# A change to a kernel

A Trainium2 kernel in raw Bass. Each change is traced through the code before it is run; then its result is given, and at the end why.

## The inputs

From the reference program:

~~~python
kernel_name = 'mk_adaln_d2_jaxref_r8_97a993'
~~~

The reference program's inputs, by name, type and shape:

~~~text
L0_attn_seq: float32 [2, 1024, 128]
L0_attn_g_norm: float32 [128]
L0_attn_W_qkv: float32 [128, 3072]
L0_attn_W_out: float32 [1024, 128]
L0_attn_pm: float32 [2, 16, 16, 64]
L0_ffn_gate_w: float32 [64, 128]
L0_ffn_gate_bias: float32 [64]
L0_ffn_Wg: float32 [64, 88, 128]
L0_ffn_Wu: float32 [64, 88, 128]
L0_ffn_Wd: float32 [64, 128, 88]
L0_ffn_Sg: float32 [176, 128]
L0_ffn_Su: float32 [176, 128]
L0_ffn_Sd: float32 [128, 176]
L0_c: float32 [2, 128]
L0_wmod: float32 [128, 768]
L1_attn_norm_w: float32 [128]
L1_attn_op_w: float32 [128, 128]
L1_attn_op_b: float32 [128]
L1_attn_f_in_w: float32 [514, 64]
L1_attn_f_conv_w: float32 [384, 4]
L1_attn_f_conv_b: float32 [384]
L1_attn_f_dt_bias: float32 [2]
L1_attn_f_A_log: float32 [2]
L1_attn_f_D: float32 [2]
L1_attn_f_gnorm_w: float32 [128]
L1_attn_f_outp_w: float32 [64, 128]
L1_attn_b_in_w: float32 [514, 64]
L1_attn_b_conv_w: float32 [384, 4]
L1_attn_b_conv_b: float32 [384]
L1_attn_b_dt_bias: float32 [2]
L1_attn_b_A_log: float32 [2]
L1_attn_b_D: float32 [2]
L1_attn_b_gnorm_w: float32 [128]
L1_attn_b_outp_w: float32 [64, 128]
L1_ffn_w_router: float32 [128, 16]
L1_ffn_b_router: float32 [16]
L1_ffn_w1: float32 [512, 128]
L1_ffn_b1: float32 [512]
L1_ffn_w2: float32 [128, 512]
L1_ffn_b2: float32 [128]
L1_c: float32 [2, 128]
L1_wmod: float32 [128, 768]
~~~

## The kernel

This version passes the check below. Parts that the changes do not touch are left out, as marked.

~~~python
from contextlib import ExitStack
import numpy as np
import concourse.bass as bass
from concourse import mybir
F32 = mybir.dt.float32
F32R = mybir.dt.float32r
BF16 = mybir.dt.bfloat16
ALU = mybir.AluOpType
ACT = mybir.ActivationFunctionType
AX = mybir.AxisListType
P = 128
BATCH, SEQ = 2, 1024
TOK = BATCH * SEQ
TILES = TOK // P
BLK = 512
BLKS = TOK // BLK
HEADS, DH, SEG, PM = 16, 64, 64, 16
PAIRS = HEADS // 2
KEYS = SEG + PM
ITER = 256
# ... lines 21 to 28 left out
CONVPAD = 6
# ... lines 30 to 34 left out
def alloc(nc, ctx):
    def sb(name, shape, dt=F32):
        return ctx.enter_context(nc.sbuf_tensor(name, shape, dt))
    def ps(name, shape, dt=F32):
        return ctx.enter_context(nc.psum_tensor(name, shape, dt))
    def sem(name):
        return ctx.enter_context(nc.semaphore(name))
    return sb, ps, sem
def stage_modulation(nc, d, g):
    with ExitStack() as ctx:
        sb, ps, sem = alloc(nc, ctx)
        ct = sb("ct", [P, 2, BATCH])
        st = sb("st", [P, 2, BATCH])
        wmod = sb("wmod", [P, 2, 6 * P])
        mag = sb("mag", [P, 2, 2, BATCH])
        sgn = sb("sgn", [P, 2, 2, BATCH])
        mp = ps("mp", [P, 2, 6, BATCH])
        s_c, s_x, s_silu, s_mod, s_dve = sem("m_c"), sem("m_x"), sem("m_silu"), sem("m_mod"), sem("m_dve")
        block = ctx.enter_context(nc.Block())
        @block.sync
        def _(sp):
            sp.dma_start(ct[:, :, :], d["ct"]).then_inc(s_c, 16)
            sp.dma_start(wmod[:, :, :], d["wmod"]).then_inc(s_c, 16)
            sp.dma_start(g.X[:, :], d["xT"]).then_inc(s_x, 16)
# ... lines 59 to 69 left out
        def _(pe):
            pe.wait_ge(s_silu, 1)
            for layer in range(2):
                for v in range(6):
                    mm = nc.tensor.matmul(mp[:, layer, v, :], wmod[:, layer, v * P:(v + 1) * P],
                                          st[:, layer, :], start=True, stop=True)
            mm.then_inc(s_mod, 1)
        @block.vector
        def _(dve):
# ... lines 79 to 85 left out
            for n, v in enumerate((1, 4)):
                nc.vector.tensor_scalar(g.mod[:, :, v, :], g.mod[:, :, v, :], 1.0, None, ALU.add).then_inc(s_dve, 1)
# ... lines 88 to 92 left out
            nc.vector.tensor_scalar(sgn[:, :, :, :], sgn[:, :, :, :], -1.0, None, ALU.add).then_inc(s_dve, 1)
            dve.wait_ge(s_dve, 11)
            nc.vector.tensor_scalar(mag[:, :, :, :], mag[:, :, :, :], 0.25, None, ALU.max).then_inc(s_dve, 1)
            dve.wait_ge(s_dve, 12)
            nc.vector.tensor_tensor(gates, mag[:, :, :, :], sgn[:, :, :, :], ALU.mult).then_inc(s_dve, 1)
def stage_norm(nc, g, tag, layer, half, rms=None, residual=None, loads=(), splits=()):
    norms = 2 if rms else 1
    scale, shift = (1, 0) if half == 0 else (4, 3)
    with ExitStack() as ctx:
        sb, ps, sem = alloc(nc, ctx)
        D, XN, SQ = (sb(tag + n, [P, TOK]) for n in ("D", "XN", "SQ"))
        ST, R = sb(tag + "ST", [P, norms, TILES]), sb(tag + "R", [P, norms, TILES])
        RH, RL = (sb(tag + n, [P, norms, TILES], F32R) for n in ("RH", "RL"))
# ... lines 106 to 119 stand in the diff
        def cols(b):
            return slice(b * BLK, (b + 1) * BLK)
        @block.sync
        def _(sp):
            for dst, src in loads:
                sp.dma_start(dst, src).then_inc(s_load, 16)
            if loads:
                sp.wait_ge(s_load, 16 * len(loads))
        @block.tensor
        def _(pe):
            def mean_square(n, b):
                i = ORDER.index((n, b))
                pe.wait_ge(s_sq, i + 1)
                if i >= 2:
                    pe.wait_ge(s_root, i - 1)
                for t in range(TB):
                    at = slice(b * BLK + t * P, b * BLK + (t + 1) * P)
                    mm = nc.tensor.matmul(ms_ps[:, i % 2, t:t + 1], SQ[:, at], g.mean_col[:, :], start=True, stop=True)
# ... lines 138 to 154 stand in the diff
                if b >= 2:
                    broadcast(0, b - 2)
            for i in range(3, len(ORDER)):
                mean_square(*ORDER[i])
                broadcast(*ORDER[i - 1])
            broadcast(*ORDER[-1])
        @block.scalar
        def _(act):
            nc.scalar.preload_act_table(ACT.Sqrt)
            def root(n, b):
                i = ORDER.index((n, b))
                act.wait_ge(s_ms, i + 1)
                nc.scalar.activation(ST[:, n, TB * b:TB * (b + 1)], ms_ps[:, i % 2, 0:TB], ACT.Sqrt,
# ... lines 168 to 174 stand in the diff
            done = 0
            for i, (n, b) in enumerate(ORDER):
                if n == 0:
                    act.wait_ge(s_cent, b + 1)
                    nc.scalar.activation(SQ[:, cols(b)], d_ps[:, b % 2, :], ACT.Square).then_inc(s_sq, 1)
                else:
                    modulate(b)
                    done += 1
                    act.wait_ge(s_h, b + 1)
                    act.wait_ge(s_ms, ORDER.index((0, b)) + 1)
                    nc.scalar.activation(SQ[:, cols(b)], g.H[:, cols(b)], ACT.Square).then_inc(s_sq, 1)
                if i >= 1:
                    root(*ORDER[i - 1])
                if 4 <= i < 4 + len(splits):
                    if i == 4:
                        act.wait_ge(s_load, 16 * len(loads))
                    raw, high, _ = splits[i - 4]
                    nc.scalar.activation(high, raw, ACT.Copy).then_inc(s_high, 1)
            root(*ORDER[-1])
            for b in range(done, BLKS):
                modulate(b)
        @block.gpsimd
        def _(pool):
            for i, (n, b) in enumerate(ORDER):
                pool.wait_ge(s_inv, 4 * i + 3)
                if i >= 2:
                    pool.wait_ge(s_r, i - 1)
# ... lines 202 to 206 left out
        def _(dve):
            def inverse(n, b):
                i, tiles = ORDER.index((n, b)), slice(TB * b, TB * (b + 1))
                dve.wait_ge(s_root, i + 1)
                nc.vector.reciprocal(R[:, n, tiles], ST[:, n, tiles]).then_inc(s_inv, 1)
                dve.wait_ge(s_inv, 4 * i + 1)
                nc.vector.tensor_copy(RH[:, n, tiles], R[:, n, tiles]).then_inc(s_inv, 1)
                dve.wait_ge(s_inv, 4 * i + 2)
                nc.vector.tensor_tensor(RL[:, n, tiles], R[:, n, tiles], RH[:, n, tiles], ALU.subtract).then_inc(s_inv, 1)
                if i >= 2:
                    dve.wait_ge(s_r, i - 1)
                nc.vector.tensor_tensor(DH[:, i % 2, :].rearrange("p (t k) -> p t k", t=TB),
                                        g.ident[:, :].unsqueeze(1).broadcast_to([P, TB, P]),
                                        RH[:, n, tiles].unsqueeze(2).broadcast_to([P, TB, P]), ALU.mult).then_inc(s_inv, 1)
            def apply(n, b):
# ... lines 222 to 233 stand in the diff
                        for c in range(BLKS):
# ... lines 235 to 241 stand in the diff
                    inverse(*ORDER[i - 1])
                if i >= 2:
                    apply(*ORDER[i - 2])
                if 5 <= i < 5 + len(splits):
                    raw, high, low = splits[i - 5]
                    dve.wait_ge(s_high, i - 4)
                    nc.vector.tensor_tensor(low, raw, high, ALU.subtract)
            inverse(*ORDER[-1])
            for n, b in ORDER[-2:]:
                apply(n, b)
NEIGHBOUR = [i ^ 1 for i in range(32)]
def attention_loads(d, g, sb):
# ... lines 254 to 261 left out
    loads = [(g.Y[:, :], d["wqk"]), (a.wv[:, :], d["wv"]), (a.wo[:, :, :], d["wo"]),
             (a.pmk[:, :, :], d["pmk"]), (a.maskb[:, :], d["maskb"]), (a.identb[:, :], d["identb"])]
    for par in range(2):
        for seg in range(SEGS):
            loads.append((a.V[SEG:KEYS, par, seg, :], d["pmv"]))
    wqk = g.Y[:, :].rearrange("p (a b) -> p a b", b=P)
    halves = [slice(0, PAIRS), slice(PAIRS, 2 * PAIRS)]
    splits = [(a.wv[:, :], a.wvh[:, :], a.wvl[:, :])] + [(wqk[:, h, :], a.wqkh[:, h, :], a.wqkl[:, h, :]) for h in halves]
    return a, loads, splits
def stage_attention(nc, d, g, a):
    with ExitStack() as ctx:
        sb, ps, sem = alloc(nc, ctx)
# ... lines 274 to 276 left out
        T = sb("T", [P, 2, 2, ITER])
# ... lines 278 to 283 left out
        PR = sb("PR", [P, 4, QG, KEYS])
        PT = sb("PT", [KEYS, 4, QG, P])
        OT = sb("OT", [P, 2, PAIRS, ITER])
# ... lines 287 to 291 left out
        s_pm, s_gh, s_gl, s_cs = (sem("a_" + n) for n in ("pm", "gh", "gl", "cs"))
        s_qk, s_rot, s_sin, s_add = (sem("a_" + n) for n in ("qk", "rot", "sin", "add"))
        s_v, s_vev = sem("a_v"), sem("a_vev")
        s_sc, s_mx, s_nm, s_exp, s_sum, s_rc, s_pr = (sem("a_" + n) for n in ("sc", "mx", "nm", "exp", "sum", "rc", "pr"))
        s_tr, s_ptev, s_av, s_oev, s_y, s_yev = (sem("a_" + n) for n in ("tr", "ptev", "av", "oev", "y", "yev"))
# ... lines 297 to 311 left out
        def _(sp):
            def load(n, par):
                src = d["cs"][bass.ds(n, 1), :, :].rearrange("o p n -> (o p) n")
# ... lines 315 to 324 left out
        def _(pe):
            def scores(it, par, u):
# ... lines 327 to 332 left out
                for j in range(QG):
                    for s in range(2):
                        mm = nc.tensor.matmul(
# ... lines 336 to 339 left out
                mm.then_inc(s_sc, 1)
            def transposes(U, u):
# ... lines 342 to 344 left out
                for j in range(QG):
                    mm = nc.tensor.transpose(pt_bank[0:KEYS, u % 2, j, :], PR[:, u % 4, j, :], g.ident[:, :])
                mm.then_inc(s_tr, 1)
            def values(U, u, it, par):
# ... lines 349 to 354 left out
                for j in range(QG):
                    for s in range(2):
                        for odd in range(2):
                            head = 2 * (QG * hh + j) + odd
                            mm = nc.tensor.matmul(o_bank[DH * odd:DH * (odd + 1), j, SEG * s:SEG * (s + 1)],
                                                  V[:, par, 2 * sp_ + s, head * DH:(head + 1) * DH],
                                                  PT[:, (u - 1 + odd) % 4, j, SEG * s:SEG * (s + 1)], start=True, stop=True)
                mm.then_inc(s_av, 1)
            def project_qk(n, par, i):
                if not (isinstance(n, int) and n == 0 and i < 2):
                    pe.wait_ge(s_rot, 2 * (n * ROPES + i - 1))
                for h in range(2):
# ... lines 367 to 369 left out
                    mm = nc.tensor.matmul(out, wqkl[:, c, :], Gh[:, par, :], start=False, stop=True)
                mm.then_inc(s_qk, 1)
# ... lines 372 to 378 left out
            def project_out(it, par, vdone):
                pe.wait_ge(s_oev, (it + 1) * (UNITS // 2))
                pe.wait_ge(s_vev, vdone)
                for hp in range(PAIRS):
                    mm = nc.tensor.matmul(v_bank[:, 0:ITER], wo[:, hp, :], OT[:, par, hp, :],
                                          start=(hp == 0), stop=(hp == PAIRS - 1))
                mm.then_inc(s_y, 1)
# ... lines 386 to 426 left out
        def _(dve):
            def low_block(n, par):
# ... lines 429 to 431 left out
                nc.vector.tensor_tensor(Gl[:, par, :], g.U[:, bass.ds(n * ITER, ITER)], Gh[:, par, :], ALU.subtract).then_inc(s_gl, 1)
# ... lines 433 to 442 left out
            def softmax_a(it, u):
# ... lines 444 to 446 left out
                nc.vector.tensor_reduce(MX[:, u % 2, :], S, AX.X, ALU.max).then_inc(s_mx, 1)
# ... lines 448 to 451 left out
            def softmax_b(it, u):
                U = it * UNITS + u
                dve.wait_ge(s_exp, U + 1)
                nc.vector.tensor_reduce(SM[:, u % 2, :], PR[:, u % 4, :, :], AX.X, ALU.add).then_inc(s_sum, 1)
# ... lines 456 to 481 left out
        def _(pool):
# ... lines 483 to 489 left out
            def add(n, par, i):
# ... lines 491 to 494 left out
                if i % 4 < 2:
                    nc.gpsimd.tensor_tensor(Q[:, par, two, :], T[:, i % 2, :, :], S[:, i % 2, :, :], ALU.add).then_inc(s_add, 1)
                else:
                    nc.gpsimd.tensor_tensor(K[:, par, two, :, 0:SEG], T[:, i % 2, :, :].rearrange("p h (s k) -> p h s k", s=SEGS),
                                            S[:, i % 2, :, :].rearrange("p h (s k) -> p h s k", s=SEGS), ALU.add).then_inc(s_add, 1)
# ... lines 500 to 512 left out
        def _(act):
# ... lines 514 to 523 left out
            def take_pt(U, u, it):
# ... lines 525 to 527 left out
                nc.scalar.activation(PT[:, u % 4, :, :], pt_bank[0:KEYS, u % 2, :, :], ACT.Copy).then_inc(s_ptev, 1)
            def take_v(n, par, v):
# ... lines 530 to 532 left out
                for s in range(2):
                    nc.scalar.activation(V[0:SEG, par, 2 * (v // 2) + s, 512 * (v % 2):512 * (v % 2 + 1)],
                                         v_bank[SEG * s:SEG * (s + 1), :], ACT.Copy).then_inc(s_vev, 1)
            def take_o(U, u, it, par):
# ... lines 537 to 539 left out
                nc.scalar.activation(OT[:, par, QG * hh:QG * (hh + 1), P * sp_:P * (sp_ + 1)], o_bank[:, :, :],
                                     ACT.Copy).then_inc(s_oev, 1)
            def take_y(it):
                act.wait_ge(s_y, it + 3)
                nc.scalar.activation(g.Y[:, bass.ds(it * ITER, ITER)], v_bank[:, 0:ITER], ACT.Copy).then_inc(s_yev, 1)
            def high_block(n, par):
                if not (isinstance(n, int) and n < 2):
                    act.wait_ge(s_v, (n - 1) * (VH // 2))
                nc.scalar.activation(Gh[:, par, :], g.U[:, bass.ds(n * ITER, ITER)], ACT.Copy).then_inc(s_gh, 1)
# ... lines 549 to 579 left out
def stage_route(nc, d, g, r, e):
    with ExitStack() as ctx:
        sb, ps, sem = alloc(nc, ctx)
# ... lines 583 to 591 left out
        SP = sb("SP", [P, TILES, 2, EXPERTS])
        lg = ps("lg", [P, 2, TILES // 2, EXPERTS])
        rt = ps("rt", [P, 2, 4, P])
        s_lg, s_sig, s_v, s_tr, s_ev, s_hh = (sem("r_" + n) for n in ("lg", "sig", "v", "tr", "ev", "hh"))
# ... lines 596 to 601 left out
        def _(pe):
            for t in range(TILES):
                mm = nc.tensor.matmul(lg[:, t // 8, t % 8, :], g.H[:, t * P:(t + 1) * P], gate[:, :], start=True, stop=True)
                if t % 8 == 7:
                    mm.then_inc(s_lg, 1)
            pe.wait_ge(s_v, ROUTE_STEPS)
            for q in range(TILES // 4):
                if q >= 2:
                    pe.wait_ge(s_ev, q - 1)
                for t in range(4):
                    mm = nc.tensor.transpose(rt[:, q % 2, t, :], SP[:, 4 * q + t, :, :], g.ident[:, :])
                mm.then_inc(s_tr, 1)
        @block.gpsimd
        def _(pool):
# ... lines 616 to 619 left out
            for n in range(AHEAD):
                pool.wait_ge(e.s_wh, n + 1)
                nc.gpsimd.tensor_tensor(e.WL[:, n, :, :], e.W[:, n, 0:3, :], e.WH[:, n, 0:3, :], ALU.subtract).then_inc(e.s_wl, 1)
        @block.scalar
        def _(act):
# ... lines 625 to 628 left out
            for b in range(BLKS):
                cols = slice(b * BLK, (b + 1) * BLK)
                nc.scalar.activation(g.Hh[:, cols], g.H[:, cols], ACT.Copy).then_inc(s_hh, 1)
            for n in range(AHEAD):
                act.wait_ge(e.s_ld[n], 16)
                nc.scalar.activation(e.WH[:, n, :, :], e.W[:, n, :, :], ACT.Copy).then_inc(e.s_wh, 1)
            for q in range(TILES // 4):
                act.wait_ge(s_tr, q + 1)
                nc.scalar.activation(g.RT[:, q * BLK:(q + 1) * BLK].rearrange("p (t k) -> p t k", t=4),
                                     rt[:, q % 2, :, :], ACT.Copy).then_inc(s_ev, 1)
        @block.vector
        def _(dve):
# ... lines 641 to 660 left out
            step(nc.vector.scalar_tensor_tensor(out=LOW[:, :, :], in0=EQ[:, :, :], scalar=-BIG, in1=SF[:, :, :],
                                                op0=ALU.mult, op1=ALU.add))
            step(nc.vector.tensor_reduce(per_group(M2), grouped(LOW), AX.X, ALU.max))
            step(nc.vector.tensor_scalar(CNT[:, :, :], CNT[:, :, :], 2.0, -BIG, ALU.is_lt, ALU.mult))
            step(nc.vector.tensor_tensor(CNT[:, :, :], CNT[:, :, :], M1[:, :, :], ALU.add))
            step(nc.vector.tensor_tensor(M2[:, :, :], M2[:, :, :], CNT[:, :, :], ALU.max))
            step(nc.vector.tensor_tensor(GA[:, :, 0:GROUPS], M1[:, :, :], M2[:, :, :], ALU.add))
# ... lines 668 to 673 left out
            step(nc.vector.tensor_scalar(LOW[:, :, :], LOW[:, :, :], 0.0, None, ALU.add))
# ... lines 675 to 680 left out
            step(nc.vector.tensor_reduce(WS[:, :], SF[:, :, :], AX.X, ALU.add))
            step(nc.vector.tensor_scalar(WS[:, :], WS[:, :], 1e-20, None, ALU.add))
# ... lines 683 to 687 left out
            step(nc.vector.tensor_tensor(SP[:, :, 1, :], SF[:, :, :], RH[:, :, :], ALU.subtract))
            assert n == ROUTE_STEPS, n
ROUTE_STEPS = 90
def stage_experts(nc, d, g, e):
# ... lines 692 to 695 left out
    with ExitStack() as ctx:
        sb, ps, sem = alloc(nc, ctx)
        W, WH, WL = e.W, e.WH, e.WL
        zero = sb("zero", [P, BLK], BF16)
        SG, TT = (sb(n, [P, 2, BLK]) for n in ("SG", "TT"))
        HH = sb("HH", [P, 4, BLK])
        HHh, HHl = (sb(n, [P, 4, BLK], F32R) for n in ("HHh", "HHl"))
        g_ps, u_ps, rb_ps, acc = (ps(n, [P, 2, BLK]) for n in ("g_ps", "u_ps", "rb_ps", "acc"))
        s_ld, s_wh, s_wl = e.s_ld, e.s_wh, e.s_wl
        s_z, s_g, s_u, s_rb, s_silu, s_t, s_hh, s_hi, s_lo, s_down, s_out = (
            sem("e_" + n) for n in ("z", "g", "u", "rb", "silu", "t", "hh", "hi", "lo", "down", "out"))
# ... lines 707 to 719 left out
        def cols(half, tb):
            return slice((half * TBS + tb) * BLK, (half * TBS + tb + 1) * BLK)
# ... lines 722 to 727 left out
        def _(sp):
            def body(half, n, k, uses, c):
# ... lines 730 to 732 left out
                sp.dma_start(W[:, k, :, :].rearrange("p a b -> p (a b)"),
                             d["w4"][bass.ds(n - half * CHUNKS, 1), :, :].rearrange("o p n -> (o p) n")).then_inc(s_ld[k], 16)
            runs(sp, body)
        @block.gpsimd
        def _(pool):
            def body(half, n, k, uses, c):
# ... lines 739 to 741 left out
                nc.gpsimd.tensor_tensor(WL[:, k, :, :], W[:, k, 0:3, :], WH[:, k, 0:3, :], ALU.subtract).then_inc(s_wl, 1)
            runs(pool, body)
        @block.tensor
        def _(pe):
# ... lines 746 to 760 left out
            def body(half, n, k, uses, c):
                for tb in range(TBS):
# ... lines 763 to 772 left out
                    three(u_ps[:, tb, :], k, 1, hi, lo, True, True).then_inc(s_u, 1)
# ... lines 774 to 786 left out
        def _(act):
            nc.scalar.preload_act_table(ACT.Silu)
            def round_weights(n, k, uses):
# ... lines 790 to 792 left out
                nc.scalar.activation(WH[:, k, :, :], W[:, k, :, :], ACT.Copy).then_inc(s_wh, 1)
            def high(U, j):
# ... lines 795 to 797 left out
                nc.scalar.activation(HHh[:, j, :], HH[:, j, :], ACT.Copy).then_inc(s_hi, 1)
            def take_sums(half):
                act.wait_ge(s_down, (half + 1) * CHUNKS * TBS)
                for tb in range(TBS):
                    nc.scalar.activation(g.Y[:, cols(half, tb)], acc[:, tb, :], ACT.Copy).then_inc(s_out, 1)
            def body(half, n, k, uses, c):
                for tb in range(TBS):
# ... lines 805 to 809 left out
                    if not early(U, 1):
                        high(U - 1, (j - 1) % 4)
# ... lines 812 to 816 left out
            high(ALL * TBS - 1, 3)
            take_sums(1)
        @block.vector
        def _(dve):
            nc.vector.memset(zero[:, :], 0.0).then_inc(s_z, 1)
            def low(U, j):
# ... lines 823 to 825 left out
                nc.vector.tensor_tensor(HHl[:, j, :], HH[:, j, :], HHh[:, j, :], ALU.subtract).then_inc(s_lo, 1)
            def body(half, n, k, uses, c):
                for tb in range(TBS):
                    U, j = n * TBS + tb, (2 * k + tb) % 4
                    dve.wait_ge(s_silu, U + 1)
                    dve.wait_ge(s_u, U + 1)
                    nc.vector.tensor_tensor(TT[:, tb, :], SG[:, tb, :], u_ps[:, tb, :], ALU.mult).then_inc(s_t, 1)
                    if not early(U, 1):
                        low(U - 1, (j - 1) % 4)
# ... lines 835 to 841 left out
            low(ALL * TBS - 1, 3)
def stage_moe(nc, d, g, r):
    with ExitStack() as ctx:
        sb, _, _ = alloc(nc, ctx)
        g.RT = sb("RT", [P, TOK], F32R)
        g.Hh, g.Hl = sb("Hh", [P, TOK], F32R), sb("Hl", [P, TOK], F32R)
        _, _, sem = alloc(nc, ctx)
        e = Shared()
        e.W = sb("W", [P, RING, 4, P])
        e.WH, e.WL = sb("WH", [P, RING, 4, P], F32R), sb("WL", [P, RING, 3, P], F32R)
        e.s_ld = [sem(f"e_ld{k}") for k in range(RING)]
        e.s_wh, e.s_wl = sem("e_wh"), sem("e_wl")
        stage_route(nc, d, g, r, e)
        stage_experts(nc, d, g, e)
W2 = SEQ + CONVPAD
DIRS = 2
def mamba_loads(d, sb):
# ... lines 859 to 864 stand in the diff
               (m.cb[:, :, :], d["cb"]), (m.dtb[:, :], d["dtb"]), (m.al[:, :], d["alog"]), (m.tri[:, :, :], d["tri"]),
               (m.wp[:, :, :], d["wp"]), (m.op[:, :], d["opT"])]
# ... lines 867 to 881 stand in the diff
        SHIFT = (3, 0)
        FAR = (-2, 2)
        block = ctx.enter_context(nc.Block())
        def blocks(eng, body):
            with eng.Fori(0, BATCH) as b:
                with eng.Fori(0, SEQ // BLK) as h:
                    for j in range(JOBS):
                        body(b, h, j, (b * (SEQ // BLK) + h) * JOBS + j)
        @block.sync
        def _(sp):
            for b in range(BATCH):
                t0 = b * SEQ
                for dst, src in ((U2[0:HD, 0, b, 3:3 + SEQ], g.U[0:HD, t0:t0 + SEQ]),
                                 (U2[HD:P, 0, b, 4:3 + SEQ], g.U[0:HD, t0:t0 + SEQ - 1]),
                                 (U2[0:HD, 1, b, 0:SEQ], g.U[HD:P, t0:t0 + SEQ]),
                                 (U2[HD:P, 1, b, 0:SEQ - 1], g.U[HD:P, t0 + 1:t0 + SEQ])):
                    sp.dma_start(dst, src).then_inc(s_u2, 16)
        @block.gpsimd
        def _(pool):
            nc.gpsimd.memset(U2[0:HD, 0, :, 0:3], 0.0).then_inc(s_pad, 1)
# ... lines 902 to 928 stand in the diff
            for k in range(2):
                for dr in range(DIRS):
                    nc.tensor.matmul(sum_ps[:, k, 2 * dr:2 * dr + 2, :], m.tri[:, 2 * dr + k, :],
                                     m.AA[:, :, 2 * dr:2 * dr + 2].rearrange("p t h -> p h t"), start=True, stop=True)
            nc.tensor.matmul(sum_ps[:, 2, :, :], g.ones[:, :], m.AA[:, :, :].rearrange("p t h -> p h t"),
                             start=True, stop=True).then_inc(s_sum, 1)
# ... lines 935 to 940 stand in the diff
            act.wait_ge(s_v, 4)
            nc.scalar.activation(LN[:, :, :], W1[:, :, :], ACT.Ln).then_inc(s_act, 1)
            nc.scalar.preload_act_table(ACT.Silu)
            def job(b, h, j, J):
                dr, c = j // 4, j % 4
                act.wait_ge(s_job, J + 1)
                at = bass.ds(b * SEQ + h * BLK, BLK)
                if c < 3:
                    nc.scalar.activation(m.XBC[:, dr, c, at], job_ps[:, j % 4, :], ACT.Silu, bias=cb[:, dr, c:c + 1]).then_inc(s_ev, 1)
                else:
                    nc.scalar.activation(m.SZ[:, dr, at], job_ps[:, j % 4, :], ACT.Silu).then_inc(s_ev, 1)
            blocks(act, job)
            act.wait_ge(s_sum, 1)
            nc.scalar.activation(m.EX[:, :, :, :], sum_ps[:, :, :, :], ACT.Exp).then_inc(s_act, 1)
        @block.vector
        def _(dve):
            n = 0
            def step(ins):
                nonlocal n
                ins.then_inc(s_v, 1)
                n += 1
                dve.wait_ge(s_v, n)
            for dr in range(DIRS):
# ... lines 964 to 969 stand in the diff
            step(nc.vector.tensor_tensor(NV[:, :, :], NV[:, :, :], VV[:, :, :], ALU.min))
            dve.wait_ge(s_act, 2)
            step(nc.vector.tensor_scalar(W1[:, :, :], E[:, :, :], 1.0, None, ALU.add))
            step(nc.vector.tensor_scalar(DD[:, :, :], W1[:, :, :], -1.0, None, ALU.add))
            step(nc.vector.tensor_scalar(IZ[:, :, :], DD[:, :, :], 0.0, None, ALU.is_equal))
            step(nc.vector.tensor_tensor(DD[:, :, :], DD[:, :, :], IZ[:, :, :], ALU.add))
            step(nc.vector.reciprocal(DD[:, :, :], DD[:, :, :]))
            dve.wait_ge(s_act, 3)
            step(nc.vector.tensor_tensor(LN[:, :, :], LN[:, :, :], IZ[:, :, :], ALU.add))
            step(nc.vector.tensor_tensor(LN[:, :, :], LN[:, :, :], E[:, :, :], ALU.mult))
            step(nc.vector.tensor_tensor(LN[:, :, :], LN[:, :, :], DD[:, :, :], ALU.mult))
            step(nc.vector.scalar_tensor_tensor(out=m.DT[:, :, :], in0=VV[:, :, :], scalar=0.0, in1=LN[:, :, :],
                                                op0=ALU.max, op1=ALU.add))
# ... lines 983 to 986 left out
def stage_mamba_scan(nc, g, m):
    SEQS, STEPS = DIRS * BATCH, SEQ // P
    with ExitStack() as ctx:
        sb, ps, sem = alloc(nc, ctx)
# ... lines 991 to 1003 left out
        (s_z, s_cp, s_ar, s_t, s_d, s_ed, s_bt, s_gm, s_dx, s_ds, s_mt, s_y, s_y1, s_y2, s_h1, s_h2, s_yt, s_yev) = (
            sem("s_" + n) for n in ("z", "cp", "ar", "t", "d", "ed", "bt", "gm", "dx", "ds", "mt", "y", "y1", "y2", "h1",
# ... lines 1006 to 1009 left out
        def tile(i, q):
            dr, b = q // BATCH, q % BATCH
            return i + b * STEPS if dr == 0 else i * -1 + (b * STEPS + STEPS - 1)
        def at(i, q, n=P):
            return bass.ds(tile(i, q) * n, n)
# ... lines 1015 to 1026 left out
        def heads(i, q, kind):
            dr = q // BATCH
            return m.EX[:, kind, 2 * dr:2 * dr + 2, bass.ds(tile(i, q), 1)].broadcast_to([P, 2, HD])
        LAST = (STEPS - 1, SEQS - 1)
        @block.scalar
        def _(act):
            nc.scalar.preload_act_table(ACT.Exp)
            def copy(i, q, U):
                if not early(U, SEQS):
                    act.wait_ge(s_y, U - (SEQS - 1))
                nc.scalar.activation(CP[:, q, :, :], m.XBC[:, q // BATCH, :, at(i, q)], ACT.Copy).then_inc(s_cp, 1)
            def body(i, q, U):
# ... lines 1039 to 1043 left out
                act.wait_ge(s_d, U + 1)
# ... lines 1045 to 1048 left out
                nc.scalar.activation(BT[:, q, :], d_ps[:, q % 2, 2, :], ACT.Copy).then_inc(s_bt, 1)
            def take_y(i, q, U):
                act.wait_ge(s_yt, U + 1)
                nc.scalar.activation(m.YB[:, q // BATCH, at(i, q)], yt_ps[:, q % 2, 0, :], ACT.Copy).then_inc(s_yev, 1)
# ... lines 1053 to 1058 left out
        def _(pool):
            def decays(i, q, U):
                dr = q // BATCH
                if not early(U):
                    pool.wait_ge(s_d, U - 1)
                shape = [P, 2, P]
                nc.gpsimd.tensor_tensor(AR[:, q % 2, :, :], m.tri[:, 2 * dr, :].unsqueeze(1).broadcast_to(shape),
                                        m.AA[:, bass.ds(tile(i, q), 1), 2 * dr:2 * dr + 2].rearrange("p o h -> p h o")
# ... lines 1067 to 1082 left out
        def _(pe):
            def phase1(i, q, U):
                dr, k = q // BATCH, q % 2
# ... lines 1086 to 1093 left out
                nc.tensor.matmul(d_ps[:, k, 0:2, :], m.tri[:, 2 * dr + 1, :], AR[:, k, :, :], start=True, stop=True)
                nc.tensor.transpose(d_ps[:, k, 2, :], CP[:, q, 1, :], g.ident[:, :]).then_inc(s_d, 1)
# ... lines 1096 to 1128 left out
        def _(dve):
            nc.vector.memset(HST[:, :, :, :], 0.0).then_inc(s_z, 1)
            def body(i, q, U):
                dr, k = q // BATCH, q % 2
                dve.wait_ge(s_t, U + 1)
                nc.vector.tensor_tensor(GM[:, k, :], t_ps[:, k, 1, :], m.tri[:, 2 * dr, :], ALU.mult).then_inc(s_gm, 1)
# ... lines 1135 to 1137 left out
                nc.vector.tensor_tensor(DX[:, k, :, :], t_ps[:, k, 0, :].rearrange("p (h c) -> p h c", h=2),
                                        m.DT[:, bass.ds(tile(i, q), 1), 2 * dr:2 * dr + 2].rearrange("p o h -> p h o")
# ... lines 1140 to 1146 left out
            def result(i, q, U):
# ... lines 1148 to 1154 left out
                nc.vector.tensor_tensor(YT[:, k, :, :], two(0), YT[:, k, :, :], ALU.add).then_inc(s_y2, 1)
                dve.wait_ge(s_h1, U + 1)
                nc.vector.tensor_tensor(HST[:, q, :, :], two(2), HD1[:, k, :, :], ALU.add).then_inc(s_h2, 1)
# ... lines 1158 to 1160 left out
def stage_mamba_output(nc, g, m):
    with ExitStack() as ctx:
        sb, ps, sem = alloc(nc, ctx)
        wp, op = m.wp, m.op
        YG = sb("YG", [P, DIRS, TOK])
        SQ = sb("oSQ", [P, 2, BLK])
        CAT = sb("CAT", [P, 2, BLK])
        ms_ps, r_ps = ps("oms", [P, 2, BLK]), ps("or", [P, 2, BLK])
        cat_ps, o_ps = ps("cat_ps", [P, 2, BLK]), ps("oo_ps", [P, 2, BLK])
        s_dl = sem("o_dl")
        s_g1, s_g2, s_sq, s_ms, s_st, s_r, s_b, s_yn, s_cat, s_cc, s_o, s_out = (
            sem("o_" + n) for n in ("g1", "g2", "sq", "ms", "st", "r", "b", "yn", "cat", "cc", "o", "out"))
# ... lines 1173 to 1176 left out
        DH, DL = sb("oDH", [P, 2, TB, P], F32R), sb("oDL", [P, 2, TB, P], F32R)
        GN, DS = (g.vec["gn_f"], g.vec["gn_b"]), (g.vec["D_f"], g.vec["D_b"])
        def cols(n):
            return slice((n // 2) * BLK, (n // 2 + 1) * BLK)
# ... lines 1181 to 1187 left out
        def _(pe):
            def mean_square(n):
# ... lines 1190 to 1192 left out
                for t in range(TB):
                    mm = nc.tensor.matmul(ms_ps[:, n % 2, t:t + 1], SQ[:, n % 2, t * P:(t + 1) * P], g.mean_col[:, :],
                                          start=True, stop=True)
                mm.then_inc(s_ms, 1)
            def broadcast(n):
                if n >= 2:
                    pe.wait_ge(s_yn, n - 1)
                pe.wait_ge(s_r, 4 * (n + 1))
                nc.tensor.matmul(r_ps[:, n % 2, :], g.onesr[:, :], DH[:, n % 2, :, :], start=True, stop=False)
                pe.wait_ge(s_dl, n + 1)
                nc.tensor.matmul(r_ps[:, n % 2, :], g.onesr[:, :], DL[:, n % 2, :, :], start=False, stop=True).then_inc(s_b, 1)
            def project(n):
                blk, dr = n // 2, n % 2
# ... lines 1206 to 1219 left out
        def _(act):
# ... lines 1221 to 1226 left out
            def root(n):
                act.wait_ge(s_ms, n + 1)
                nc.scalar.activation(ST[:, n, :], ms_ps[:, n % 2, 0:TB], ACT.Sqrt, bias=g.eps5).then_inc(s_st, 1)
            def take_cat(n):
                blk = n // 2
                if n % 2:
# ... lines 1233 to 1235 left out
                    nc.scalar.activation(CAT[:, blk % 2, :], cat_ps[:, blk % 2, :], ACT.Copy).then_inc(s_cc, 1)
            steps((square, 0), (root, 1), (take_cat, 3))
        @block.gpsimd
        def _(pool):
            def gate(n):
                dr = n % 2
                pool.wait_ge(s_g1, n + 1)
                nc.gpsimd.tensor_tensor(YG[:, dr, cols(n)], YG[:, dr, cols(n)], m.SZ[:, dr, cols(n)], ALU.mult).then_inc(s_g2, 1)
            def diagonal(n):
                pool.wait_ge(s_r, 4 * n + 3)
# ... lines 1246 to 1251 left out
        def _(dve):
            def skip(n):
                dr = n % 2
                nc.vector.scalar_tensor_tensor(out=YG[:, dr, cols(n)], in0=m.XBC[:, dr, 0, cols(n)], scalar=DS[dr],
                                               in1=m.YB[:, dr, cols(n)], op0=ALU.mult, op1=ALU.add).then_inc(s_g1, 1)
            def inverse(n):
                dve.wait_ge(s_st, n + 1)
                nc.vector.reciprocal(R[:, n, :], ST[:, n, :]).then_inc(s_r, 1)
                dve.wait_ge(s_r, 4 * n + 1)
                nc.vector.tensor_copy(RH[:, n, :], R[:, n, :]).then_inc(s_r, 1)
                dve.wait_ge(s_r, 4 * n + 2)
                nc.vector.tensor_tensor(RL[:, n, :], R[:, n, :], RH[:, n, :], ALU.subtract).then_inc(s_r, 1)
                if n >= 2:
                    dve.wait_ge(s_b, n - 1)
                nc.vector.tensor_tensor(DH[:, n % 2, :, :], g.ident[:, :].unsqueeze(1).broadcast_to([P, TB, P]),
                                        RH[:, n, :].unsqueeze(2).broadcast_to([P, TB, P]), ALU.mult).then_inc(s_r, 1)
            def normalise(n):
# ... lines 1269 to 1271 left out
                nc.vector.scalar_tensor_tensor(out=y, in0=y, scalar=GN[n % 2], in1=r_ps[:, n % 2, :],
                                               op0=ALU.mult, op1=ALU.mult).then_inc(s_yn, 1)
            def finish(n):
                blk = n // 2
                if n % 2:
                    dve.wait_ge(s_o, blk + 1)
                    nc.vector.scalar_tensor_tensor(out=g.Y[:, cols(n)], in0=o_ps[:, blk % 2, :], scalar=g.vec["op_b"],
                                                   in1=g.H[:, cols(n)], op0=ALU.add, op1=ALU.add).then_inc(s_out, 1)
            steps((skip, 0), (inverse, 2), (normalise, 3), (finish, 5))
def stage_mamba(nc, g, m):
    with ExitStack() as ctx:
        sb, _, _ = alloc(nc, ctx)
        m.XBC, m.SZ = sb("XBC", [P, DIRS, 3, TOK]), sb("SZ", [P, DIRS, TOK])
        m.DT, m.AA, m.EX = sb("DT", [P, TILES, 4]), sb("AA", [P, TILES, 4]), sb("EX", [P, 3, 4, TILES])
        stage_mamba_project(nc, g, m)
        with ExitStack() as inner:
            m.YB = inner.enter_context(nc.sbuf_tensor("YB", [P, DIRS, TOK], F32))
# ... lines 1289 to 1297 left out
def stage_ffn(nc, g, f, out):
    CH = HID1 // P
    with ExitStack() as ctx:
        sb, ps, sem = alloc(nc, ctx)
# ... lines 1302 to 1304 left out
        PA, PR = sb("PA", [P, TILES, BLOCKS16 + FTOP]), sb("fPR", [P, TILES, BLOCKS16 + FTOP])
        T8, MK = sb("fT8", [P, TILES, 8]), sb("MK", shape, BF16)
        MKT = sb("MKT", [BLOCKS16, TOK], BF16)
        HR = sb("HR", [P, CH, TOK])
        lg = ps("flg", [P, 512])
        mt_ps = ps("mt_ps", [BLOCKS16, 8, P], BF16)
        h_ps, mb_ps, y_ps = ps("fh", [P, 2, BLK]), ps("fmb", [P, 2, BLK]), ps("fy", [P, 2, BLK])
        s_lg, s_v, s_exp, s_mt, s_mev, s_h, s_hr, s_mb, s_hm, s_y, s_yb, s_x, s_out = (
            sem("f_" + n) for n in ("lg", "v", "exp", "mt", "mev", "h", "hr", "mb", "hm", "y", "yb", "x", "out"))
        JOBS = BLKS * CH
        def cols(b):
            return slice(b * BLK, (b + 1) * BLK)
        block = ctx.enter_context(nc.Block())
        @block.sync
        def _(sp):
            for b in range(BLKS):
                sp.wait_ge(s_x, b + 1)
                sp.dma_start(out[:, cols(b)], g.X[:, cols(b)]).then_inc(s_out, 16)
            sp.wait_ge(s_out, 16 * BLKS)
        @block.tensor
        def _(pe):
            for t in range(TILES):
                mm = nc.tensor.matmul(lg[:, t * BLOCKS16:(t + 1) * BLOCKS16], g.H[:, t * P:(t + 1) * P], wr[:, :],
                                      start=True, stop=True)
            mm.then_inc(s_lg, 1)
            for J in range(JOBS):
                if J >= 2:
                    pe.wait_ge(s_hr, J - 1)
                nc.tensor.matmul(h_ps[:, J % 2, :], w1[:, (J % CH) * P:(J % CH + 1) * P], g.H[:, cols(J // CH)],
                                 start=True, stop=True).then_inc(s_h, 1)
            pe.wait_ge(s_v, FFN_STEPS)
            for half in range(2):
                if half:
                    pe.wait_ge(s_mev, 1)
                for t in range(8):
                    mm = nc.tensor.transpose(mt_ps[:, t, :], MK[:, 8 * half + t, :], identb[:, :])
                mm.then_inc(s_mt, 1)
            for J in range(JOBS + 1):
# ... lines 1343 to 1348 left out
                if J >= 1:
# ... lines 1350 to 1354 left out
                    mm = nc.tensor.matmul(y_ps[:, b % 2, :], w2[:, c, :], HR[:, c, cols(b)], start=(c == 0), stop=(c == CH - 1))
                    if c == CH - 1:
                        mm.then_inc(s_y, 1)
        @block.scalar
        def _(act):
            nc.scalar.preload_act_table(ACT.Exp)
            for J in range(JOBS):
# ... lines 1362 to 1364 left out
                act.wait_ge(s_h, J + 1)
                nc.scalar.activation(HR[:, J % CH, cols(J // CH)], h_ps[:, J % 2, :], ACT.Relu,
                                     bias=b1[:, J % CH:J % CH + 1]).then_inc(s_hr, 1)
            for half in range(2):
                act.wait_ge(s_mt, half + 1)
                nc.scalar.activation(MKT[:, half * SEQ:(half + 1) * SEQ].rearrange("e (t k) -> e t k", t=8),
                                     mt_ps[:, :, :], ACT.Copy).then_inc(s_mev, 1)
            for b in range(BLKS):
                act.wait_ge(s_y, b + 1)
                nc.scalar.activation(g.Y[:, cols(b)], y_ps[:, b % 2, :], ACT.Identity, bias=g.vec["b2"]).then_inc(s_yb, 1)
        @block.vector
        def _(dve):
# ... lines 1377 to 1385 left out
            step(nc.vector.tensor_tensor(V[:, :, :], lg[:, 0:TILES * BLOCKS16].rearrange("p (t e) -> p t e", t=TILES),
                                         br[:, :].unsqueeze(1).broadcast_to(shape), ALU.add))
            step(nc.vector.tensor_reduce(MX[:, :], V[:, :, :], AX.X, ALU.max))
            step(nc.vector.tensor_tensor(V[:, :, :], V[:, :, :], over(MX), ALU.subtract))
# ... lines 1390 to 1393 left out
            step(nc.vector.tensor_reduce(SM[:, :], V[:, :, :], AX.X, ALU.add))
# ... lines 1395 to 1402 left out
            for J in range(JOBS):
                at = HR[:, J % CH, cols(J // CH)]
                dve.wait_ge(s_mb, J + 1)
                dve.wait_ge(s_hr, J + 1)
                nc.vector.tensor_tensor(at, at, mb_ps[:, J % 2, :], ALU.mult).then_inc(s_hm, 1)
            for b in range(BLKS):
                batch = b * BLK // SEQ
                dve.wait_ge(s_yb, b + 1)
                nc.vector.scalar_tensor_tensor(out=g.X[:, cols(b)], in0=g.Y[:, cols(b)],
                                               scalar=g.mod[:, 1, 5, batch:batch + 1], in1=g.X[:, cols(b)],
                                               op0=ALU.mult, op1=ALU.add).then_inc(s_x, 1)
FFN_STEPS = 43
VECS = ("g_norm", "norm_w", "op_b", "b2", "gn_f", "gn_b", "D_f", "D_b")
def program(nc, d, out):
    with ExitStack() as ctx:
        sb, _, _ = alloc(nc, ctx)
        g = Shared()
        g.X, g.H, g.U, g.Y = (sb(n, [P, TOK]) for n in ("X", "H", "U", "Y"))
        g.mod, g.vecs = sb("mod", [P, 2, 6, BATCH]), sb("vecs", [P, len(VECS)])
        g.ident, g.center, g.ones = (sb(n, [P, P]) for n in ("ident", "center", "ones"))
        g.onesr = sb("onesr", [P, P], F32R)
        g.mean_col, g.eps = sb("mean_col", [P, 1]), sb("eps", [P, 2])
        g.eps5, g.eps_machine = g.eps[:, 0:1], g.eps[:, 1:2]
        g.vec = {n: g.vecs[:, i:i + 1] for i, n in enumerate(VECS)}
        stage_modulation(nc, d, g)
        with ExitStack() as scope:
            a, loads, splits = attention_loads(d, g, alloc(nc, scope)[0])
            stage_norm(nc, g, "n0", 0, 0, rms=(g.vec["g_norm"], g.eps_machine), loads=loads, splits=splits)
            stage_attention(nc, d, g, a)
        with ExitStack() as scope:
            r, loads = route_loads(d, alloc(nc, scope)[0])
            stage_norm(nc, g, "n1", 0, 1, residual=(0, 2), loads=loads)
# ... lines 1435 to 1441 stand in the diff
            stage_norm(nc, g, "n3", 1, 1, residual=(1, 2), loads=loads)
            stage_ffn(nc, g, f, out)
def constants():
    def bits(a):
        return np.ascontiguousarray((np.ascontiguousarray(a, np.float32).view(np.uint32) >> 16).astype(np.uint16))
    inv = (1.0 / np.float32(10000.0) ** (np.arange(0, DH, 2, dtype=np.float32) / np.float32(DH))).astype(np.float32)
    ang = np.repeat(np.arange(SEQ, dtype=np.float32)[:, None] * inv, 2, axis=-1)
    sign = np.where(np.arange(DH) % 2 == 0, np.float32(-1), np.float32(1))
    cs = np.stack([np.cos(ang), np.sin(ang) * sign])
    cs = np.tile(cs.transpose(2, 1, 0), (2, BATCH, 1))
# ... lines 1452 to 1466 left out
def layouts(x, sel):
# ... lines 1468 to 1494 left out
    L["wz"] = np.stack([np.concatenate([m[:, 0:P], np.zeros((HD, P), m.dtype)]) for m in inw], 1)
    wdt = np.zeros((P, 4), np.float32)
    wdt[0:HD, 0:2], wdt[HD:P, 2:4] = inw[0][:, 4 * P:], inw[1][:, 4 * P:]
    L["wdt"] = wdt
    cw = [a[f"L1_attn_{k}_conv_w"].T for k in dirs]
    L["cw"] = np.stack([np.stack([np.repeat(m[[3 - 2 * q, 2 - 2 * q]], HD, axis=0) for q in range(2)], 1) for m in cw], 1)
    L["cb"] = np.stack([a[f"L1_attn_{k}_conv_b"].reshape(3, P).T for k in dirs], 1)
    L["dtb"] = np.broadcast_to(np.concatenate([a[f"L1_attn_{k}_dt_bias"] for k in dirs]), (P, 4))
# ... lines 1503 to 1511 left out
def kernel(**inputs):
# ... lines 1513 to 1523 left out
    return np.ascontiguousarray(r.results[0]["out_xT"].T).reshape(BATCH, SEQ, P)
~~~

## The check

Each version is built for the chip and then run in the instruction-level simulator with its race detector on. The run must end, and the outputs must be finite and agree with the reference within bounds. A version can fail by a data race, a semaphore race, a deadlock, NaN or inf, wrong values, a read of memory that it has not written, or a refusal by the build. The simulator fills memory that was never written with NaN and refuses most reads of bytes that still belong to an earlier tile.

## Change 1, to the kernel above

~~~diff
--- before.py
+++ after.py
@@ -106,14 +106,13 @@
         DH, DL = (sb(tag + n, [P, 2, BLK], F32R) for n in ("DH", "DL"))
         d_ps, ms_ps, r_ps = (ps(tag + n, [P, 2, BLK]) for n in ("d_ps", "ms_ps", "r_ps"))
         s_cent, s_d, s_sq, s_ms, s_root, s_inv = (sem(tag + n) for n in ("cent", "d", "sq", "ms", "root", "inv"))
-        s_r, s_xn, s_h = (sem(tag + n) for n in ("r", "xn", "h"))
+        s_r, s_ap, s_h = (sem(tag + n) for n in ("r", "ap", "h"))
         s_dl = sem(tag + "dl")
-        s_u = sem(tag + "u") if rms else None
-        s_res = sem(tag + "res") if residual else None
         s_load = sem(tag + "load") if loads else None
         s_high = sem(tag + "high") if splits else None
         block = ctx.enter_context(nc.Block())
         TB = BLK // P
+        RES = BLKS if residual else 0
         ORDER = [(0, b) for b in range(BLKS)]
         if rms:
             ORDER = [(0, 0), (0, 1), (0, 2), (0, 3), (1, 0), (1, 1), (1, 2), (1, 3)]
@@ -138,17 +137,17 @@
                 mm.then_inc(s_ms, 1)
             def broadcast(n, b):
                 i = ORDER.index((n, b))
-                for m, c in ORDER[max(i - 2, 0):max(i - 1, 0)]:
-                    pe.wait_ge(s_xn if m == 0 else s_u, c + 1)
+                if i >= 2:
+                    pe.wait_ge(s_ap, i - 1)
                 pe.wait_ge(s_inv, 4 * (i + 1))
                 nc.tensor.matmul(r_ps[:, i % 2, :], g.onesr[:, :], DH[:, i % 2, :], start=True, stop=False)
                 pe.wait_ge(s_dl, i + 1)
                 nc.tensor.matmul(r_ps[:, i % 2, :], g.onesr[:, :], DL[:, i % 2, :], start=False, stop=True).then_inc(s_r, 1)
             for b in range(BLKS):
                 if residual:
-                    pe.wait_ge(s_res, b + 1)
+                    pe.wait_ge(s_d, b + 1)
                 if b >= 2:
-                    pe.wait_ge(s_d, b - 1)
+                    pe.wait_ge(s_d, RES + b - 1)
                 nc.tensor.matmul(d_ps[:, b % 2, :], g.center[:, :], g.X[:, cols(b)], start=True, stop=True).then_inc(s_cent, 1)
                 if b >= 1:
                     mean_square(0, b - 1)
@@ -168,7 +167,7 @@
                                      bias=(rms[1] if n else g.eps5)).then_inc(s_root, 1)
             def modulate(b):
                 batch = b * BLK // SEQ
-                act.wait_ge(s_xn, b + 1)
+                act.wait_ge(s_ap, b + 1)
                 nc.scalar.activation(g.H[:, cols(b)], XN[:, cols(b)], ACT.Identity,
                                      scale=g.mod[:, layer, scale, batch:batch + 1],
                                      bias=g.mod[:, layer, shift, batch:batch + 1]).then_inc(s_h, 1)
@@ -222,12 +221,12 @@
                 i = ORDER.index((n, b))
                 dve.wait_ge(s_r, i + 1)
                 if n == 0:
-                    dve.wait_ge(s_d, b + 1)
-                    nc.vector.tensor_tensor(XN[:, cols(b)], D[:, cols(b)], r_ps[:, i % 2, :], ALU.mult).then_inc(s_xn, 1)
+                    dve.wait_ge(s_d, RES + b + 1)
+                    nc.vector.tensor_tensor(XN[:, cols(b)], D[:, cols(b)], r_ps[:, i % 2, :], ALU.mult).then_inc(s_ap, 1)
                 else:
                     dve.wait_ge(s_h, b + 1)
                     nc.vector.scalar_tensor_tensor(out=g.U[:, cols(b)], in0=g.H[:, cols(b)], scalar=rms[0],
-                                                   in1=r_ps[:, i % 2, :], op0=ALU.mult, op1=ALU.mult).then_inc(s_u, 1)
+                                                   in1=r_ps[:, i % 2, :], op0=ALU.mult, op1=ALU.mult).then_inc(s_ap, 1)
             for i, (n, b) in enumerate(ORDER):
                 if n == 0:
                     if residual and b == 0:
@@ -235,7 +234,7 @@
                             batch = c * BLK // SEQ
                             nc.vector.scalar_tensor_tensor(out=g.X[:, cols(c)], in0=g.Y[:, cols(c)],
                                                            scalar=g.mod[:, residual[0], residual[1], batch:batch + 1],
-                                                           in1=g.X[:, cols(c)], op0=ALU.mult, op1=ALU.add).then_inc(s_res, 1)
+                                                           in1=g.X[:, cols(c)], op0=ALU.mult, op1=ALU.add).then_inc(s_d, 1)
                     dve.wait_ge(s_sq, ORDER.index((0, b)) + 1)
                     nc.vector.tensor_copy(D[:, cols(b)], d_ps[:, b % 2, :]).then_inc(s_d, 1)
                 if i >= 1:
@@ -859,6 +858,7 @@
     m = Shared()
     m.wx, m.cw = sb("wx", [P, DIRS, 3 * P]), sb("cw", [P, DIRS, 2, 3 * P])
     m.wz, m.wdt = sb("wz", [P, DIRS, P]), sb("wdt", [P, 4])
+    m.wzh, m.wzl = (sb(n, [P, DIRS, P], F32R) for n in ("wzh", "wzl"))
     m.cb, m.dtb, m.al = sb("cb", [P, DIRS, 3]), sb("dtb", [P, 4]), sb("al", [P, 4])
     m.tri, m.wp, m.op = sb("tri", [P, 4, P]), sb("wp", [P, DIRS, HD]), sb("op", [P, P])
     return m, [(m.wx[:, :, :], d["wxbc"]), (m.cw[:, :, :, :], d["cw"]), (m.wz[:, :, :], d["wz"]), (m.wdt[:, :], d["wdt"]),
@@ -867,15 +867,18 @@
 def stage_mamba_project(nc, g, m):
     with ExitStack() as ctx:
         sb, ps, sem = alloc(nc, ctx)
-        U2 = sb("U2", [P, DIRS, BATCH, W2])
+        U2h, U2l = (sb(n, [P, DIRS, BATCH, W2], F32R) for n in ("U2h", "U2l"))
+        U2 = U2l[:, :, :, :].bitcast(F32)
+        wch, wcl = (sb(n, [P, DIRS, 2, 3 * P], F32R) for n in ("wch", "wcl"))
         wc = sb("wc", [P, DIRS, 2, 3 * P])
-        wx, cw, wz, wdt, cb, dtb, al = m.wx, m.cw, m.wz, m.wdt, m.cb, m.dtb, m.al
+        wx, cw, wdt, cb, dtb, al = m.wx, m.cw, m.wdt, m.cb, m.dtb, m.al
         A = sb("A", [P, 4])
         shape = [P, TILES, 4]
         VV, NV, E, W1, DD, IZ, LN = (sb(n, shape) for n in ("VV", "NV", "E", "W1", "DD", "IZ", "LN"))
         job_ps = ps("job_ps", [P, 4, BLK])
         dt_ps = ps("dt_ps", shape)
         sum_ps = ps("sum_ps", [P, 3, 4, TILES])
+        s_u2h, s_u2l, s_wch, s_wcl = (sem("p_" + n) for n in ("u2h", "u2l", "wch", "wcl"))
         s_u2, s_pad, s_wc, s_dt, s_v, s_act, s_job, s_ev, s_sum = (
             sem("p_" + n) for n in ("u2", "pad", "wc", "dt", "v", "act", "job", "ev", "sum"))
         JOBS = 4 * DIRS
@@ -902,27 +905,28 @@
             nc.gpsimd.memset(U2[HD:P, 0, :, 0:4], 0.0).then_inc(s_pad, 1)
             nc.gpsimd.memset(U2[0:HD, 1, :, SEQ:W2], 0.0).then_inc(s_pad, 1)
             nc.gpsimd.memset(U2[HD:P, 1, :, SEQ - 1:W2], 0.0).then_inc(s_pad, 1)
+            pool.wait_ge(s_pad, 4)
+            nc.gpsimd.memset(U2[:, 0, :, 3 + SEQ:W2], 0.0).then_inc(s_pad, 1)
         @block.tensor
         def _(pe):
             for t in range(TILES):
                 mm = nc.tensor.matmul(dt_ps[:, t, :], g.U[:, t * P:(t + 1) * P], wdt[:, :], start=True, stop=True)
             mm.then_inc(s_dt, 1)
-            pe.wait_ge(s_pad, 4)
-            pe.wait_ge(s_u2, 128)
-            pe.wait_ge(s_wc, 1)
+            pe.wait_ge(s_wcl, 1)
+            pe.wait_ge(s_u2l, DIRS * BATCH)
             def job(b, h, j, J):
                 dr, c = j // 4, j % 4
                 pe.wait_ge(s_ev, J + 1)
                 base = dr * BATCH * W2 + SHIFT[dr]
-                flat = U2[:, :, :, :].rearrange("p a b c -> p (a b c)")
-                if c < 3:
-                    for q in range(2):
-                        mm = nc.tensor.matmul(job_ps[:, j % 4, :], wc[:, dr, q, c * P:(c + 1) * P],
-                                              flat[:, bass.ds(b * W2 + h * BLK + (base + q * FAR[dr]), BLK)],
-                                              start=(q == 0), stop=(q == 1))
-                else:
-                    mm = nc.tensor.matmul(job_ps[:, j % 4, :], wz[:, dr, :],
-                                          flat[:, bass.ds(b * W2 + h * BLK + base, BLK)], start=True, stop=True)
+                high, low = (t[:, :, :, :].rearrange("p a b c -> p (a b c)") for t in (U2h, U2l))
+                pairs = 2 if c < 3 else 1
+                for q in range(pairs):
+                    wh, wl = ((wch[:, dr, q, c * P:(c + 1) * P], wcl[:, dr, q, c * P:(c + 1) * P]) if c < 3 else
+                              (m.wzh[:, dr, :], m.wzl[:, dr, :]))
+                    at = bass.ds(b * W2 + h * BLK + (base + q * FAR[dr]), BLK)
+                    nc.tensor.matmul(job_ps[:, j % 4, :], wh, high[:, at], start=(q == 0), stop=False)
+                    nc.tensor.matmul(job_ps[:, j % 4, :], wh, low[:, at], start=False, stop=False)
+                    mm = nc.tensor.matmul(job_ps[:, j % 4, :], wl, high[:, at], start=False, stop=(q == pairs - 1))
                 mm.then_inc(s_job, 1)
             blocks(pe, job)
             pe.wait_ge(s_v, PROJECT_STEPS)
@@ -935,6 +939,13 @@
         @block.scalar
         def _(act):
             act.sem_inc(s_ev, 4)
+            act.wait_ge(s_wc, 1)
+            nc.scalar.activation(wch[:, :, :, :], wc[:, :, :, :], ACT.Copy).then_inc(s_wch, 1)
+            act.wait_ge(s_pad, 5)
+            act.wait_ge(s_u2, 128)
+            for dr in range(DIRS):
+                for b in range(BATCH):
+                    nc.scalar.activation(U2h[:, dr, b, :], U2[:, dr, b, :], ACT.Copy).then_inc(s_u2h, 1)
             nc.scalar.activation(A[:, :], al[:, :], ACT.Exp).then_inc(s_act, 1)
             act.wait_ge(s_v, 3)
             nc.scalar.activation(E[:, :, :], NV[:, :, :], ACT.Exp).then_inc(s_act, 1)
@@ -964,6 +975,12 @@
                 mm = nc.vector.tensor_tensor(wc[:, dr, :, :], cw[:, dr, :, :],
                                              wx[:, dr, :].unsqueeze(1).broadcast_to([P, 2, 3 * P]), ALU.mult)
             mm.then_inc(s_wc, 1)
+            dve.wait_ge(s_wch, 1)
+            nc.vector.tensor_tensor(wcl[:, :, :, :], wc[:, :, :, :], wch[:, :, :, :], ALU.subtract).then_inc(s_wcl, 1)
+            for dr in range(DIRS):
+                for b in range(BATCH):
+                    dve.wait_ge(s_u2h, dr * BATCH + b + 1)
+                    nc.vector.tensor_tensor(U2l[:, dr, b, :], U2[:, dr, b, :], U2h[:, dr, b, :], ALU.subtract).then_inc(s_u2l, 1)
             dve.wait_ge(s_dt, 1)
             step(nc.vector.tensor_tensor(VV[:, :, :], dt_ps[:, :, :], dtb[:, :].unsqueeze(1).broadcast_to(shape), ALU.add))
             step(nc.vector.tensor_scalar(NV[:, :, :], VV[:, :, :], -1.0, None, ALU.mult))
@@ -1435,7 +1452,8 @@
             stage_moe(nc, d, g, r)
         with ExitStack() as scope:
             m, loads = mamba_loads(d, alloc(nc, scope)[0])
-            stage_norm(nc, g, "n2", 1, 0, rms=(g.vec["norm_w"], g.eps5), residual=(0, 5), loads=loads)
+            stage_norm(nc, g, "n2", 1, 0, rms=(g.vec["norm_w"], g.eps5), residual=(0, 5), loads=loads,
+                       splits=[(m.wz[:, :, :], m.wzh[:, :, :], m.wzl[:, :, :])])
             stage_mamba(nc, g, m)
         with ExitStack() as scope:
             f, loads = ffn_loads(d, alloc(nc, scope)[0])
~~~

### Trace

1. The diff, hunk by hunk.
- stage_norm semaphores: `s_xn` and `s_u` merge into `s_ap`; `s_res` goes; `RES = BLKS if residual else 0`.
- `broadcast` waits `s_ap >= i - 1`; centring waits use `s_d`.
- `modulate` waits `s_ap >= b + 1`.
- `apply`: waits `s_d >= RES + b + 1`, both forms increment `s_ap`.
- The residual op increments `s_d`.
- mamba_loads: new F32R `wzh`, `wzl`.
- stage_mamba_project: F32R `U2h`, `U2l`, `wch`, `wcl`; `U2` becomes an F32 bitcast of `U2l`; four new semaphores.
- GpSimd: a fifth memset. PE: new waits, three F32R matmuls per pair.
- ScalarE: copies into `wch`, `U2h`. VectorE: subtracts into `wcl`, `U2l`.
- program: n2 gets one split for `wz`.

2. `s_ap`. BLKS = 2048/512 = 4. VectorE runs `apply(*ORDER[i - 2])` and then the last two, so apply of index j is increment j+1. Old broadcast at i waited for the apply of ORDER[i-2]; that is count i-1. i=2: 1; i=5: ORDER[3], 4; i=7: ORDER[5]=(1,1), 6. All match the new wait. `modulate(b)`: the n=0 entries are indices 0..3 in both ORDER forms, so count b+1 is XN block b. Only VectorE increments, a strict FIFO by the Trainium skill, PSUM page, so the counts keep their meaning.

3. `s_d` with a residual. At i=0 VectorE issues four residual ops, counts 1..4, before any D copy; copies take 5..8. PE b=0 waits 1, b=3 waits 4: X block b is final. The bank wait at b=2 is 4+1 = 5, the copy of block 0 out of `d_ps[:, 0]`; b=3 waits 6. `apply` b=0 waits 5, b=3 waits 8. Without a residual RES=0 and the values are the old ones. Can PE stall? b=2 needs copy 0, which needs `s_sq >= 1`, from `s_cent >= 1`, from b=0. The chain is unchanged.

4. Semaphore count. n2 loses `u` and `res` and gains `high`; the project stage gains four, 13 in all. The allocator's limit is not printed; the scan stage names 18 and attention more than 23, so a per-stage limit is not reached.

5. The `wz` split in n2. ORDER has 8 entries. ScalarE at i=4 waits `s_load >= 16 * len(loads)`, copies `raw` to `wzh`, increments `s_high`. VectorE at i=5 waits `s_high >= 1` and writes `wzl`. Shapes are all [128, 2, 128]. The subtract has no increment; its reader is in a later block, and the block exit code is not printed. Six VectorE-waited steps follow it in the same stage (`inverse` waits on `s_inv`), on a FIFO engine.

6. Coverage of `U2`. W2 = 1030. The new copy reads `U2[:, dr, b, :]` whole, so every column needs a writer.
- dr 0, partitions 0:HD: memset 0:3, DMA 3:1027, new memset 1027:1030.
- dr 0, HD:P: memset 0:4, DMA 4:1027, new memset 1027:1030.
- dr 1, 0:HD: DMA 0:1024, memset 1024:1030. HD:P: DMA 0:1023, memset 1023:1030.
No gap, and no memset overlaps a DMA range. The fifth memset follows `pool.wait_ge(s_pad, 4)`.

7. Order around `U2h`, `U2l`. ScalarE waits `s_pad >= 5` and `s_u2 >= 128`; 8 DMAs × 16 = 128, the full count. It copies (0,0),(0,1),(1,0),(1,1), counts 1..4. VectorE waits `dr * BATCH + b + 1` = 1,2,3,4 before overwriting the same slice. In-place subtract has exact overlap of out and in0. ScalarE's next read is a different slice. PE waits `s_u2l >= 4`; through `s_u2h` this also orders `U2h`.

8. `wc` chain. `s_wc` sits on the last of two `wc` writes. ScalarE waits it, writes `wch`, `s_wch` = 1. VectorE waits `s_wch >= 1`, which also orders its own read of `wc` after its writes, and writes `wcl`. PE waits `s_wcl >= 1`. Cycle? VectorE waits on ScalarE (`s_wch`, `s_u2h`), ScalarE on `s_wc`, pool and DMAs, then `s_v >= 3`, which needs `s_dt`, incremented before PE's new waits. `s_ev` is raised by 4 first. No cycle forms. The new VectorE ops bypass `step`, so PROJECT_STEPS and the `s_v` counts stand.

9. Matmuls. j=0, q=0, b=h=0: offset 3; q=1: 1. Last: dr 1, base 2060, b=1,h=1,q=1: 1030+512+2060+2 = 3604, end 4116 ≤ 4120. `start` only on the first matmul, one bank per j%4, N=512, output from partition 0. Both operands are F32R tensors. Sum: wh·high + wh·low + wl·high, only wl·low dropped, second order. The Trainium skill does not say how float32r rounds.

10. SBUF space, per partition, at the project stage. Program scope: X,H,U,Y 32768; mod 96; vecs 32; ident, center, ones, onesr 2048; mean_col, eps 12: 34956. Mamba loads, HD = 64: wx 3072, cw 6144, wz/wzh/wzl 3072, wdt 16, cb 24, dtb 16, al 16, tri 2048, wp 512, op 512: 15432. stage_mamba: XBC 2·3·2048·4 = 49152, SZ 16384, DT 256, AA 256, EX 768: 66816. Project: U2h, U2l 2×16480 = 32960; wch, wcl, wc 18432; A 16; seven × 256 = 1792: 53200. Total 170404 B, about 166 KiB, against about 208 KiB usable by the Trainium skill, SBUF page. The scan and output stages carry 2 KiB more from `wzh`, `wzl`; their allocations are partly left out.

11. Operand legality of `U2`. It is an F32 view of an F32R tensor. Who writes `U2l` and under what type? Eight SP DMAs and five GpSimd memsets write through the F32 view; source `g.U` is F32, so source and destination dtype agree and the DMA is a plain copy, not a cast. The Trainium skill, DMA page, says a float32r destination always casts and a cast is GpSimd-only; the view is what avoids that on SP, provided the check goes by the view's dtype. A second question: the F32R matmul reads a tensor that also has F32-typed writers. Every byte PE reads was last written by the VectorE subtract with F32R output, over the full slice. Whether the build traces the last writer or all writers of the tensor, the Trainium skill does not say. This stays open. VectorE's two SBUF inputs both start at partition 0.

12. Neighbours. ScalarE: `activation(A, al, Exp)` after the copies touches none of their bytes. VectorE: the VV step follows `s_dt` and shares nothing with `U2l`. The removed PE waits on `s_pad`, `s_u2`, `s_wc` are all implied by steps 7 and 8.

13. Weighing. No printed line yields a race, a cycle, an unwritten read or an overflow. The riskiest new access is the in-place overwrite of `U2l` through its F32 alias, ordered by `dve.wait_ge(s_u2h, dr * BATCH + b + 1)` and read after `pe.wait_ge(s_u2l, DIRS * BATCH)`. The remaining risk is a build refusal over F32-typed writes into a tensor consumed as F32R, possible but not shown by the code. The forecast is a pass, with moderate confidence.

Verdict before the run: it passes the check (chance of passing: 62 in 100).

### Result

The version passed the check.

## Why change 1 passed

A near version read memory that it had not written, or went out of bounds:

~~~text
RuntimeError: Attempt to read data for sbuf tensor U2l (id: 121) accessed memory that's potentially conflicting with
  - K (line 37, 
~~~

From that version to this one:

~~~diff
--- before.py
+++ after.py
@@ -906,4 +906,6 @@
             nc.gpsimd.memset(U2[0:HD, 1, :, SEQ:W2], 0.0).then_inc(s_pad, 1)
             nc.gpsimd.memset(U2[HD:P, 1, :, SEQ - 1:W2], 0.0).then_inc(s_pad, 1)
+            pool.wait_ge(s_pad, 4)
+            nc.gpsimd.memset(U2[:, 0, :, 3 + SEQ:W2], 0.0).then_inc(s_pad, 1)
         @block.tensor
         def _(pe):
@@ -940,5 +942,5 @@
             act.wait_ge(s_wc, 1)
             nc.scalar.activation(wch[:, :, :, :], wc[:, :, :, :], ACT.Copy).then_inc(s_wch, 1)
-            act.wait_ge(s_pad, 4)
+            act.wait_ge(s_pad, 5)
             act.wait_ge(s_u2, 128)
             for dr in range(DIRS):
~~~

The change adds whole-row reads of `U2`, which before only the PE read, through windows. ScalarE now copies `U2[:, dr, b, :]` into `U2h`, and VectorE subtracts over the same slice: all W2 = 1030 columns. For dr 0 the DMAs stop at column 3 + SEQ = 1027 and the old memsets cover only 0:3 and 0:4, so 1027:1030 had no writer. In the earlier passing kernel that gap did no harm: the dr 0 matmuls read at `SHIFT` 3 and at 1, ending at most at 3 + 512 + 512 = 1027.

The rule comes from the message and the check: most reads of bytes not yet written under the tensor's name are refused. The near version lacks `nc.gpsimd.memset(U2[:, 0, :, 3 + SEQ:W2], 0.0)`, and its run stops on a read of `U2l`, the tensor under the `U2` view, conflicting with `K`, an attention-stage tile. The message names no instruction; the reader is likely the ScalarE copy at dr 0, b 0. `act.wait_ge(s_pad, 5)` orders the copy after all five memsets.

On a chip the stale columns would likely reach no matmul (not run).

The trace in hindsight. Step 6 decided it: the coverage table lists "new memset 1027:1030" as the only writer of the dr 0 tail, and step 7 ties the copy to `s_pad >= 5`. Step 5's count of six holds for the `s_inv` waits: after the subtract at i=5, `inverse` runs three times (i=6, i=7, final), with two `s_inv` waits each. One slip in step 4: it says attention names "more than 23" semaphores, but the printed lines name exactly 23. Step 5 also rested on the unprinted block exit, and steps 4 and 10 on unprinted limits, allocations and HD = 64. The result settles step 11's doubt for this kernel, in the build and simulator: the F32-view DMAs from `g.U` and the memsets into the F32R tensor `U2l` are accepted. It settles nothing about float32r on the chip.

To carry over. When a change adds a whole-row copy or split of a padded buffer that was read only through windows before, list the writer of every column per partition range, and check that the reader's wait counts any new memset.
